# A change to a kernel

A Trainium2 kernel in raw Bass. Each change is traced through the code before it is run; then its result is given, and at the end why.

## The inputs

From the reference program:

~~~python
kernel_name = 'mk_gnn_ffn_d4_gnn_r16_f70b1a'
~~~

The reference program's inputs, by name, type and shape:

~~~text
x: float32 [3125, 256]
src: int32 [103125]
dst: int32 [103125]
edge_attr_64: float32 [103125, 64]
edge_type_8: int32 [103125]
edge_weight: float32 [103125]
node_type_4: int32 [3125]
L0_gnn_w: float32 [256, 256]
L0_gnn_b: float32 [256]
L0_ffn_sW1: float32 [256, 256]
L0_ffn_sb1: float32 [256]
L0_ffn_sW2: float32 [256, 128]
L0_ffn_sb2: float32 [128]
L0_ffn_sW3: float32 [128, 256]
L0_ffn_sb3: float32 [256]
L0_ffn_eW1: float32 [4, 256, 128]
L0_ffn_eb1: float32 [4, 128]
L0_ffn_eW2: float32 [4, 128, 64]
L0_ffn_eb2: float32 [4, 64]
L0_ffn_eW3: float32 [4, 64, 256]
L0_ffn_eb3: float32 [4, 256]
L0_ffn_gW: float32 [256, 4]
L0_ffn_gb: float32 [4]
L1_gnn_k_linears: float32 [4, 256, 256]
L1_gnn_q_linears: float32 [4, 256, 256]
L1_gnn_v_linears: float32 [4, 256, 256]
L1_gnn_a_linears: float32 [4, 256, 256]
L1_gnn_relation_att: float32 [8, 4, 64, 64]
L1_gnn_relation_msg: float32 [8, 4, 64, 64]
L1_gnn_relation_pri: float32 [8, 4]
L1_gnn_skip: float32 [4]
L1_ffn_gamma: float32 [256]
L1_ffn_beta: float32 [256]
L1_ffn_Wr: float32 [256, 8]
L1_ffn_br: float32 [8]
L1_ffn_W1: float32 [8, 256, 512]
L1_ffn_b1: float32 [8, 512]
L1_ffn_W2: float32 [8, 512, 256]
L1_ffn_b2: float32 [8, 256]
L2_gnn_Wq: float32 [256, 256]
L2_gnn_Wk: float32 [256, 256]
L2_gnn_Wv: float32 [256, 256]
L2_gnn_W1: float32 [64, 256]
L2_gnn_b1: float32 [256]
L2_gnn_W2: float32 [256, 8]
L2_gnn_b2: float32 [8]
L2_gnn_Wo: float32 [256, 256]
L2_gnn_bo: float32 [256]
L2_ffn_Wr: float32 [256, 8]
L2_ffn_br: float32 [8]
L2_ffn_ln_g: float32 [8, 256]
L2_ffn_ln_b: float32 [8, 256]
L2_ffn_W1: float32 [8, 256, 1024]
L2_ffn_b1: float32 [8, 1024]
L2_ffn_W2: float32 [8, 1024, 256]
L2_ffn_b2: float32 [8, 256]
L3_gnn_W: float32 [256, 256]
L3_gnn_a_src: float32 [256]
L3_gnn_a_dst: float32 [256]
L3_gnn_bias: float32 [256]
L3_ffn_Wr: float32 [256, 8]
L3_ffn_br: float32 [8]
L3_ffn_W1: float32 [8, 256, 256]
L3_ffn_b1: float32 [8, 256]
L3_ffn_g1: float32 [8, 256]
L3_ffn_be1: float32 [8, 256]
L3_ffn_m1: float32 [8, 256]
L3_ffn_v1: float32 [8, 256]
L3_ffn_W2: float32 [8, 256, 256]
L3_ffn_b2: float32 [8, 256]
L3_ffn_g2: float32 [8, 256]
L3_ffn_be2: float32 [8, 256]
L3_ffn_m2: float32 [8, 256]
L3_ffn_v2: float32 [8, 256]
L3_ffn_Wo: float32 [8, 256, 256]
L3_ffn_bo: float32 [8, 256]
~~~

## The kernel

This version passes the check below. Parts that the changes do not touch are left out, as marked.

~~~python
from contextlib import ExitStack
import numpy as np
import concourse.bass as bass
from concourse import mybir
F32 = mybir.dt.float32
BF16 = mybir.dt.bfloat16
I32 = mybir.dt.int32
ACT = mybir.ActivationFunctionType
ALU = mybir.AluOpType
AX = mybir.AxisListType
P = 128
NODES, EDGES, D = 3125, 103125, 256
KK = D // P
TILES = -(-NODES // P)
NPAD = TILES * P
# ... lines 16 to 18 left out
BATCH = 13
# ... lines 20 to 80 left out
def setup(k):
# ... lines 82 to 90 left out
    k.slot_pens = [nc.dram_tensor(f"slot_pen_{n}", [1, places * P], F32, kind="Internal").ap()
                   for n in ("same", "first", "last")]
# ... lines 93 to 154 left out
def align_edges(k):
# ... lines 156 to 163 left out
    with k.phase() as ph:
# ... lines 165 to 176 left out
        rel, pens = ph.sb("rel", [P, Q, P], BF16), [ph.sb(f"pen_{n}", [P, Q, P]) for n in ("same", "first", "last")]
# ... lines 178 to 392 left out
def edge_tables(k):
    nc, a = k.nc, k.a
    with k.phase() as ph:
# ... lines 396 to 415 left out
        with nc.Block() as block:
# ... lines 417 to 491 left out
            def _(pe):
                pe.sem_inc(hot_free, 2)
                def add(u, first, last):
                    for j in range(BATCH):
                        ins = pe.matmul(degree[:, 0:4 * TILES], hot_lane[:, u, :, j],
                                        tile_w[:, u, :, :, j].rearrange("p n t -> p (n t)"),
                                        start=first and j == 0, stop=last and j == BATCH - 1)
                    return ins
                def turn(i, first=False, last=False):
                    for u in range(2):
                        b = i * 2 + u
                        pe.wait_ge(hot, b + 1)
                        ins = add(u, first and u == 0, last and u == 1)
                        ins.then_inc(summed if last and u == 1 else hot_free, 1)
                turn(0, first=True)
# ... lines 507 to 785 left out
def scatter_sum(k, table, copies):
    nc = k.nc
    with k.phase() as ph:
# ... lines 789 to 792 left out
        earlier = ph.sb("earlier", [P, P])
        lane = ph.sb("lane", [P, 1])
        before = ph.sb("before", [P, 2, BATCH])
# ... lines 796 to 814 left out
        with nc.Block() as block:
            @block.sync
            def _(sp):
                base = sp.alloc_register(ph._name("window_base"))
                def load(i, u):
# ... lines 820 to 824 left out
                    for j in range(BATCH):
# ... lines 826 to 829 left out
                        first = nc.snap(base, min_val=0, max_val=NPAD)
                        sp.dma_start(window[:, u, j, :], table[bass.ds(first, P), :]).then_inc(window_in[u], 16)
# ... lines 832 to 925 left out
            def _(dve):
# ... lines 927 to 935 left out
                with dve.Fori(0, BATCHES // 2) as i:
                    for u in range(2):
# ... lines 938 to 943 left out
                        for j in range(BATCH):
# ... lines 945 to 948 left out
                            ins = dve.scalar_tensor_tensor(junk[:, j, :], others, mine, earlier[:, :], ALU.is_equal,
                                                           ALU.mult, accum_out=before[:, u, j:j + 1])
# ... lines 951 to 953 left out
                        step(dve.tensor_scalar(before[:, u, :], before[:, u, :], 0.0, None, ALU.is_gt))
                        s0 = row_of[:, bass.ds(c, BATCH)]
                        step(dve.tensor_scalar(mixed[:, 0:BATCH], s0, -1.0, lane[:, 0:1], ALU.mult, ALU.add))
                        step(dve.tensor_tensor(mixed[:, 0:BATCH], mixed[:, 0:BATCH], before[:, u, :], ALU.mult))
# ... lines 958 to 993 left out
    def add(self, dve, g):
        k, total = self.k, self.parts[:, g % 2, 0, :, :]
        at = slice(g * UNROLL, (g + 1) * UNROLL)
        if g == 0:
            dve.wait_ge(self.bias_in, 16)
        dve.wait_ge(self.parts_in[g], 16 * SUM_COPIES)
        for m in range(1, SUM_COPIES):
            dve.tensor_tensor(total, total, self.parts[:, g % 2, m, :, :], ALU.add).then_inc(self.summing, 1)
            self.done += 1
            dve.wait_ge(self.summing, self.done)
        for u in range(UNROLL):
            t = g * UNROLL + u
            dve.scalar_tensor_tensor(total[:, u, :], total[:, u, :], k.dinv[:, t:t + 1], self.bias[:, :], ALU.mult, ALU.add
                                     ).then_inc(self.summing, 1)
        self.done += UNROLL
        dve.wait_ge(self.summing, self.done)
        dve.scalar_tensor_tensor(k.x[:, at, :], total, 0.0, k.x[:, at, :], ALU.max, ALU.add).then_inc(self.summing, 1)
        self.done += 1
        dve.wait_ge(self.summing, self.done)
        dve.sem_inc(self.emptied, 1)
def gate_weights(k, logits, gates, experts, kind, bias=None, chosen=None):
    nc = k.nc
    E = experts
# ... lines 1017 to 1256 left out
def assign_slots(k, d, xn, chosen, gates, second_part, out_bias):
    nc = k.nc
    E, NB = d.experts, d.blocks
    with k.phase() as ph:
# ... lines 1261 to 1263 left out
        blocks, block_end, first = (ph.sb(n, [P, E]) for n in ("blocks", "block_end", "first"))
# ... lines 1265 to 1268 left out
        V, NU, HALVES = 2 * TILES, d.units, 32.0
# ... lines 1270 to 1272 left out
        second, empty, node, unused = (ph.sb(n, [P, NU]) for n in ("second", "empty", "node", "unused"))
# ... lines 1274 to 1278 left out
        with nc.Block() as block:
# ... lines 1280 to 1315 left out
            def _(dve):
# ... lines 1317 to 1331 left out
                step(dve.tensor_tensor(first[:, :], block_end[:, :], blocks[:, :], ALU.subtract))
                step(dve.scalar_tensor_tensor(rank[:, :, :], first[:, :].unsqueeze(2).to_broadcast([P, E, TILES]),
# ... lines 1334 to 1370 left out
                step(dve.tensor_scalar(second[:, :], visit_of, HALVES, None, ALU.is_gt))
                step(dve.tensor_scalar(empty[:, :], visit_of, 0.5, None, ALU.is_lt))
                step(dve.scalar_tensor_tensor(node[:, :], second[:, :], -HALVES, visit_of, ALU.mult, ALU.add))
# ... lines 1374 to 1376 left out
                step(dve.scalar_tensor_tensor(node[:, :], second[:, :], float(NPAD), node[:, :], ALU.mult, ALU.add))
                step(dve.tensor_tensor(empty[:, :], empty[:, :], unused[:, :], ALU.mult))
                step(dve.tensor_tensor(d.target[:, :], node[:, :], empty[:, :], ALU.add))
def expert_blocks(k, d, first_part):
    nc = k.nc
    E, C, H, NB = d.experts, d.chunks, d.hidden, d.blocks
# ... lines 1383 to 1572 left out
def attention_pass(k, table, qs, heads, sums, bias=None):
    nc = k.nc
    H, B, HD, NB, U = heads, SLOT_BATCH, D // heads, SLOT_BATCHES, SLOT_UNIT
    W, R, E = H * (HD + 1), B * H, U * P
# ... lines 1577 to 1582 left out
    with k.phase() as ph:
# ... lines 1584 to 1599 left out
        bank = ph.ps("small", [P, 512])
# ... lines 1601 to 1612 left out
        share_in, share_out, change_full, lowered, exp_out = (
            ph.sem(n) for n in ("share_in", "share_out", "change_full", "lowered", "exp_out"))
# ... lines 1615 to 1635 left out
        with nc.Block() as block:
            @block.sync
            def _(sp):
# ... lines 1639 to 1663 left out
                def load(t, first, left):
                    after, second = later(t, 1), later(t, 2)
                    if left > 1:
                        load_rel(second, 0)
                        load_rel(second, 1)
                    if left:
                        load_pens(after)
                    if left > 1 and bias is not None:
                        load_bias(second)
# ... lines 1673 to 1683 left out
            def _(pool):
                def gather(t, first, left):
                    b, u = number(t), t[1]
                    pool.wait_ge(index_staged, b + 1)
                    for g in range(GROUPS):
# ... lines 1689 to 1695 left out
                        if not first:
# ... lines 1697 to 1708 left out
            def _(act):
# ... lines 1710 to 1727 left out
                def batch(t, first, left):
# ... lines 1729 to 1738 left out
                    act.wait_ge(lowered, b + 1)
# ... lines 1740 to 1743 left out
                            for h in range(2):
                                act.wait_ge(rows_in[u * 2 + n][h], both_turns(t, 16 * HALF_U))
                        act.sem_inc(go, 1)
                        stage(later(t, 2))
                    keep_hot(t, 1, 0)
                    keep_hot(t, 1, 1)
                    act.wait_ge(exp_out, b * 2 + 2)
                    for j in range((MADE - 2) * HALF_U, U):
                        for h in range(H):
                            act.activation(messages[:, 1, j, h, 0:HD], rows[:, u * 2 + 1, j, D + h * HD:D + (h + 1) * HD],
                                           ACT.Copy, scale=messages[:, 1, j, h, HD:HD + 1]).then_inc(pieced, 1)
                act.wait_ge(cleared, 5)
                for u in range(2):
                    stage((0, u))
                batches(act, batch)
            @block.tensor
            def _(pe):
                tiles = [pe.alloc_register(ph._name(f"query_tile{n}")) for n in range(2)]
                pe.sem_inc(summed, GROUPS)
                pe.sem_inc(hot_full, 8)
                pe.sem_inc(bias_full, 2)
                pe.wait_ge(cleared, 5)
                def queries(t, g):
                    b, n = number(t), g // (GROUPS // 2)
                    reg = tiles[g % 2]
                    pe.reg_load(reg, k.slot_tile[0:1, bass.ds(b * GROUPS + g, 1)])
                    tile = nc.snap(reg, min_val=0, max_val=TILES - 1)
                    if g % (GROUPS // 2) == 0:
                        pe.wait_ge(spread_full, b * 2 + (n + 3))
                    pe.wait_ge(q_out, b * GROUPS + (g + 1))
                    for r in range(RUN):
                        for m in range(3):
                            ins = pe.matmul(q_ps[g % QUERY_BANKS][:, r, :], spread[:, t[1] * 2 + n, g * RUN % U + r, :],
                                            qs[:, bass.ds(tile, 1), m, :], start=m == 0, stop=m == 2)
                    ins.then_inc(q_full, 1)
                def turn_hot(t, n, h):
                    pe.wait_ge(hot_out, number(t) * 4 + (n * 2 + h + 1))
                    for j in range(HALF_U):
                        ins = pe.matmul(hot_ps[:, j, :], spread[:, t[1] * 2 + n, h * HALF_U + j, :], k.ident_b[:, :],
                                        start=True, stop=True)
                    ins.then_inc(hot_full, 1)
                def add_up(t, g):
                    b, n = number(t), g // (GROUPS // 2)
                    if g * RUN % HALF_U == 0:
                        half = g * RUN // HALF_U
                        pe.wait_ge(hot_out, b * 4 + (half + 2))
                        if half < MADE:
                            pe.wait_ge(weighted, b * MADE + (2 * MADE + half + 1))
                        else:
                            pe.wait_ge(pieced, b * PIECES + (2 * PIECES + (half - MADE + 1) * HALF_PIECES))
                    pe.wait_ge(added, b * GROUPS + (g + 1))
                    for r in range(RUN):
                        j = g * RUN % U + r
                        ins = pe.matmul(sum_ps[g % 2][:, 0:W], hot[:, n, j, :],
                                        messages[:, n, j, :, :].rearrange("p h d -> p (h d)"),
                                        start=r == 0, stop=r == RUN - 1)
                    ins.then_inc(summed, 1)
                def turn_bias(t):
                    b, u = number(t), t[1]
                    pe.wait_ge(rescaled, b)
                    pe.wait_ge(bias_in[u], both_turns(t, 16 * B))
                    pe.sem_inc(turning, 1)
                    pe.transpose(bias_ps, bias_rows[:, u, :], k.ident[0:R, 0:R]).then_inc(bias_full, 1)
                def turn_scores(t):
                    pe.wait_ge(reduced, number(t) * REDUCED + 1)
                    pe.wait_ge(scored, number(t) + 1)
                    pe.sem_inc(turning, 1)
                    pe.transpose(s_ps, sc[:, t[1], :, :].rearrange("p j h -> p (j h)"), k.ident[:, :]).then_inc(s_full, 1)
                def turn_ends(t):
                    pe.wait_ge(scanned, number(t) + 1)
                    pe.sem_inc(turning, 1)
                    pe.transpose(ends_ps[:, 0:R], top[:, P - 1:P], k.ident[0:R, 0:R])
                    pe.transpose(ends_ps[:, R:2 * R], top[:, 0:1], k.ident[0:R, 0:R]).then_inc(ends_full, 1)
                def turn_joins(t):
                    pe.wait_ge(joined, number(t) + 1)
                    pe.sem_inc(turning, 1)
                    for n in range(2):
                        ins = pe.matmul(joins_ps[:, n:n + 1], joins[0:1, n, :, :].rearrange("o i h -> o (i h)"), one[0:1, :],
                                        start=True, stop=True)
                    ins.then_inc(joins_full, 1)
                def spread_change(t):
                    b = number(t)
                    pe.wait_ge(share_out, b + 1)
                    pe.wait_ge(hot_out, b * 4 + 2)
                    pe.sem_inc(turning, 1)
                    pe.matmul(change_ps, hot[0:1, 0, 0, :], share[0:1, :], start=True, stop=False)
                    pe.matmul(change_ps, hot[0:1, 0, 0, :], less[0:1, :], start=False, stop=True).then_inc(change_full, 1)
                def turn_tops(t):
                    pe.wait_ge(topped, number(t) + 2)
                    pe.sem_inc(turning, 1)
                    pe.transpose(top_ps, top[:, :], k.ident[0:R, 0:R]).then_inc(top_full, 1)
                def batch(t, first, left):
                    before, after, second = later(t, -1), later(t, 1), later(t, 2)
                    if not first:
                        add_up(before, 4)
                    turn_hot(t, 0, 0)
                    if not first:
                        add_up(before, 5)
                    turn_hot(t, 0, 1)
                    if left:
                        queries(after, 4)
# ... lines 1845 to 1850 stand in the diff
                    if not first:
# ... lines 1852 to 1859 stand in the diff
                    if left and bias is not None:
                        turn_bias(after)
                    add_up(t, 0)
                    add_up(t, 1)
                    if left > 1:
                        for g in range(4):
                            queries(second, g)
                    add_up(t, 2)
                    if left:
                        turn_scores(after)
                    add_up(t, 3)
                    if left:
                        turn_ends(after)
                for g in range(4):
                    queries((0, 0), g)
                if bias is not None:
                    turn_bias((0, 0))
                for g in range(4, GROUPS):
                    queries((0, 0), g)
                for g in range(4):
                    queries((0, 1), g)
                turn_scores((0, 0))
                turn_ends((0, 0))
                batches(pe, batch)
                for g in range(4, GROUPS):
                    add_up((LAST, TURN - 1), g)
            @block.vector
            def _(dve):
                tiles = [dve.alloc_register(ph._name(f"sum_tile{g}")) for g in range(GROUPS)]
                step, link_step = Chain(dve, chained), Chain(dve, linked)
                links = 4
                dve.sem_inc(spread_full, 2)
                dve.sem_inc(topped, 1)
                dve.sem_inc(q_out, QUERY_BANKS)
                dve.sem_inc(hot_out, 1)
                dve.sem_inc(weighted, 2 * MADE)
                dve.sem_inc(pieced, 2 * PIECES)
                dve.sem_inc(added, 2)
                dve.memset(sums[:, :, :, :], 0.0).then_inc(cleared, 1)
                dve.memset(one[0:1, :], 1.0).then_inc(cleared, 1)
                dve.memset(less[0:1, :], -1.0).then_inc(cleared, 1)
                dve.memset(same[:, P:P + 1], -BIG).then_inc(cleared, 1)
                dve.memset(ends[0:1, :, :, :], -BIG).then_inc(cleared, 1)
                dve.wait_ge(cleared, 5)
                dve.sem_inc(ends_out, 1)
                def spread_out(t, n):
                    dve.wait_ge(rel_in[n], number(t) * 16 + 16)
                    dve.wait_ge(hot_full, number(t) * 4 + (n * 2 + 2))
                    dve.tensor_scalar(spread[:, t[1] * 2 + n, :, :].rearrange("p j e -> p (j e)"), rel[:, n, :],
                                      k.lane_col[:, 0:1], None, ALU.is_equal).then_inc(spread_full, 1)
                def multiply(t, g):
                    unit, half = t[1] * 2 + g * RUN // U, g * RUN % U // HALF_U
                    if g * RUN % HALF_U == 0:
                        dve.wait_ge(rows_in[unit][half], both_turns(t, 16 * HALF_U))
                    dve.wait_ge(q_full, number(t) * GROUPS + (g + 1))
                    keys = rows[:, unit, g * RUN % U:g * RUN % U + RUN, 0:D]
                    dve.tensor_tensor(keys, q_ps[g % QUERY_BANKS][:, :, :], keys, ALU.mult).then_inc(q_out, 1)
                def reduce(t, n, meanwhile=None):
                    b = number(t)
                    dve.wait_ge(q_out, b * GROUPS + ((n + 1) * (GROUPS // 2) + QUERY_BANKS))
                    products = rows[:, t[1] * 2 + n, :, 0:D].rearrange("p j (h d) -> p j h d", h=H)
                    ins = dve.tensor_reduce(sc[:, t[1], n * U:(n + 1) * U, :], products, AX.X, ALU.add)
                    ins.then_inc(scored if n and bias is None else reduced, 1)
                    if meanwhile is not None:
                        for g in range(5, GROUPS):
                            tile_of(meanwhile, g)
                    if n and bias is not None:
                        dve.wait_ge(reduced, b * 2 + 2)
                        dve.wait_ge(bias_full, b + 3)
                        dve.tensor_tensor(sc[:, t[1], :, :], sc[:, t[1], :, :], bias_ps.rearrange("p (j h) -> p j h", h=H), ALU.add
                                          ).then_inc(scored, 1)
                def tile_of(t, g):
                    dve.reg_load(tiles[g], k.slot_tile[0:1, bass.ds(number(t) * GROUPS + g, 1)])
                def add(t, g):
                    b = number(t)
                    tile = nc.snap(tiles[g], min_val=0, max_val=TILES - 1)
                    mine = sums[:, bass.ds(tile, 1), :, :].rearrange("p a h d -> p (a h d)")
                    dve.wait_ge(summed, b * GROUPS + (GROUPS + g + 1))
                    if g == 0:
                        dve.wait_ge(rescaled, b + 1)
                    dve.wait_ge(added, b * GROUPS + (g + 2))
                    dve.tensor_tensor(mine, mine, sum_ps[g % 2][:, 0:W], ALU.add).then_inc(added, 1)
                def scan_chunks(t):
                    b = number(t)
                    step.base, step.n = b, 0
                    dve.wait_ge(pens_in, b * 80 + 80)
                    dve.wait_ge(s_full, b + 1)
                    step(dve.tensor_tensor_scan(top[:, :], same[:, 0:P], s_ps, -BIG, ALU.add, ALU.max))
                    dve.tensor_tensor_scan(top[:, ::-1], same[:, P:0:-1], top[:, ::-1], -BIG, ALU.add, ALU.max
                                           ).then_inc(scanned, 1)
                def join_chunks(t):
                    b = number(t)
                    link_step.base, link_step.n = b * links, 0
                    dve.wait_ge(ends_out, b * 3 + 3)
                    flat = "o n h i -> o (n h i)"
                    link_step(dve.tensor_tensor_scan(merged[0:1, :, :, :].rearrange(flat),
                                                     link[0:1, :, :].rearrange("o n m -> o (n m)"),
                                                     ends[0:1, :, :, :].rearrange(flat), -BIG, ALU.add, ALU.max))
                    for n in range(2):
                        into = joins[0:1, n, ::1 - 2 * n, :]
                        ins = dve.tensor_tensor(into, merged[0:1, n, :, 0:B].rearrange("o h i -> o i h"),
                                                cont[0:1, n, :].unsqueeze(2).to_broadcast([1, B, H]), ALU.add)
                    link_step(ins)
                    dve.sem_inc(joined, 1)
                    link_step(dve.tensor_tensor(newest[0:1, :], joins[0:1, 0, 0, :], merged[0:1, 1, :, B], ALU.max))
                    dve.tensor_tensor(kept[0:1, :], joins[0:1, 0, 0, :], newest[0:1, :], ALU.subtract).then_inc(share_in, 1)
                def raise_tops(t):
                    dve.wait_ge(joins_out, number(t) + 1)
                    link_step(dve.scalar_tensor_tensor(top[:, :], in_first[:, :], joined_in[:, 0:1], top[:, :], ALU.add, ALU.max))
                    assert link_step.n == links
                    dve.scalar_tensor_tensor(top[:, :], in_last[:, :], joined_in[:, 1:2], top[:, :], ALU.add, ALU.max
                                             ).then_inc(topped, 1)
                def lower(t):
                    dve.wait_ge(top_full, number(t) + 1)
                    dve.tensor_tensor(below[:, :, :], sc[:, t[1], :, :], top_ps.rearrange("p (j h) -> p j h", h=H),
                                      ALU.subtract).then_inc(lowered, 1)
                def rescale(t):
                    b = number(t)
                    tile = nc.snap(tiles[0], min_val=0, max_val=TILES - 1)
                    mine = sums[:, bass.ds(tile, 1), :, :].rearrange("p a h d -> p (a h) d")
                    dve.wait_ge(added, b * GROUPS + 2)
                    dve.wait_ge(change_full, b + 1)
                    dve.scalar_tensor_tensor(mine, change_ps.unsqueeze(2).to_broadcast([P, H, HD + 1]), 1.0, mine,
                                             ALU.add, ALU.mult).then_inc(rescaled, 1)
                def weigh(t, n, h):
                    at = slice(h * HALF_U, (h + 1) * HALF_U)
                    if h == 0:
                        dve.wait_ge(exp_out, number(t) * 2 + (n + 1))
                    dve.tensor_tensor(messages[:, n, at, :, 0:HD],
                                      rows[:, t[1] * 2 + n, at, D:2 * D].rearrange("p j (h d) -> p j h d", h=H),
                                      messages[:, n, at, :, HD].unsqueeze(3).to_broadcast([P, HALF_U, H, HD]), ALU.mult
                                      ).then_inc(weighted, 1)
                def batch(t, first, left):
                    before, after, second = later(t, -1), later(t, 1), later(t, 2)
                    if left:
                        spread_out(after, 1)
                        multiply(after, 0)
                    join_chunks(t)
                    if not first:
                        add(before, 4)
                    if left:
                        multiply(after, 1)
                    if not first:
                        add(before, 5)
                    if left:
                        multiply(after, 2)
# ... lines 2006 to 2028 stand in the diff
                    add(t, 0)
                    if left:
                        multiply(after, GROUPS - 1)
                    if MADE > 2:
                        add(t, 1)
                    if left:
                        reduce(after, 1, t)
                    else:
                        for g in range(5, GROUPS):
                            tile_of(t, g)
                    if MADE > 2:
                        weigh(t, 1, 0)
                    else:
                        add(t, 1)
                    add(t, 2)
                    if left:
                        scan_chunks(after)
                    add(t, 3)
                spread_out((0, 0), 0)
                spread_out((0, 0), 1)
                spread_out((0, 1), 0)
                for g in range(GROUPS):
                    multiply((0, 0), g)
                for n in range(2):
                    reduce((0, 0), n)
                scan_chunks((0, 0))
                batches(dve, batch)
                for g in range(4, GROUPS):
                    add((LAST, TURN - 1), g)
                dve.wait_ge(added, NB * GROUPS + 2)
def normalized_sums(k, sums, heads, out):
    HD = D // heads
    with k.phase() as ph:
        share, chained = ph.sb("share", [P, TILES, heads]), ph.sem("chained")
        with k.nc.Block() as block:
            @block.vector
            def _(dve):
                step = Chain(dve, chained)
                step(dve.tensor_scalar(share[:, :, :], sums[:, :, :, HD], 0.5, None, ALU.max))
                step(dve.reciprocal(share[:, :, :], share[:, :, :]))
                for t in range(TILES):
                    ins = dve.tensor_tensor(out[:, t, :].rearrange("p (h d) -> p h d", h=heads), sums[:, t, :, 0:HD],
                                            share[:, t, :].unsqueeze(2).to_broadcast([P, heads, HD]), ALU.mult)
                step(ins)
class TypedWeights:
    def __init__(self, k, ph):
        self.weights = ph.sb("typed_w", [P, 3, TYPES, KK, D])
        self.blocks = ph.sb("relation_blocks", [P, 2, KK, RELS, P])
        self.pri = ph.sb("pri", [P, KK, RELS])
        self.loaded, self.zeroed, self.blocked = ph.sem("typed_loaded"), ph.sem("blocks_zeroed"), ph.sem("blocks_in")
    def clear(self, pool):
        pool.memset(self.blocks[:, :, :, :, :], 0.0).then_inc(self.zeroed, 1)
    def begin(self, sp, a):
        HD = D // L1_HEADS
        sp.dma_start(self.weights[:, :, :, :, :], a["L1_gnn_w"]).then_inc(self.loaded, 16)
        sp.dma_start(self.pri[:, :, :], a["L1_gnn_pri"]).then_inc(self.loaded, 16)
        sp.wait_ge(self.zeroed, 1)
        for n, name in enumerate(("L1_gnn_att", "L1_gnn_msg")):
            for h in range(2):
                at = slice(h * HD, (h + 1) * HD)
                for o in range(KK):
                    sp.dma_start(self.blocks[at, n, o, :, at], a[name][at, o, :, :]).then_inc(self.blocked, 16)
def typed_tables(k, ahead, xn, kinds, qs, table, eps=1e-5):
    nc, a = k.nc, k.a
    HD = D // L1_HEADS
    PAIR = 2 * P
    TURNS = (TILES + 1) // 2
    with k.phase() as ph:
        weights, blocks, pri = ahead.weights, ahead.blocks, ahead.pri
        loaded, blocked = ahead.loaded, ahead.blocked
        U, G = UNROLL, TILES // UNROLL
        stats, mv = ph.sb("stats", [P, TILES, 6]), ph.sb("mv", [P, TILES, 2])
        std, shift = ph.sb("std", [P, TILES]), ph.sb("shift", [P, TILES])
        counted, aggregated, spreads, rooted, inverse, scaled, normal = (
            ph.sem(n) for n in ("counted", "aggregated", "spreads", "rooted", "inverse", "scaled", "normal"))
        ring = ph.sb("tile_ring", [P, 2, D])
        diag = ph.sb("diag", [P, 2, TYPES, P])
        masked = ph.sb("masked", [P, KK, TYPES, PAIR])
        kvT = ph.sb("kvT", [P, 2, KK, PAIR])
        stage = ph.sb("stage", [P, 2, RELS, 2, D])
# ... lines 2109 to 2389 left out
def gat_pass(k, table, dst_scores, sums):
    nc = k.nc
    B, NB, U = SLOT_BATCH, SLOT_BATCHES, SLOT_UNIT
    W, E = D + 2, U * P
# ... lines 2394 to 2396 left out
    with k.phase() as ph:
# ... lines 2398 to 2415 left out
        bank = ph.ps("small", [P, 512])
# ... lines 2417 to 2427 left out
        share_in, share_out, change_full, lowered, exp_out = (
            ph.sem(n) for n in ("share_in", "share_out", "change_full", "lowered", "exp_out"))
# ... lines 2430 to 2448 left out
        with nc.Block() as block:
            @block.sync
            def _(sp):
# ... lines 2452 to 2467 left out
                def load(t, first, left):
# ... lines 2469 to 2480 left out
            def _(pool):
                def gather(t, first, left):
                    b, u = number(t), t[1]
                    pool.wait_ge(index_staged, b + 1)
                    for g in range(GROUPS):
                        n, h = g // 4, g // 2 % 2
                        pool.wait_ge(summed, b * GROUPS + (g + 1))
                        if not first:
# ... lines 2489 to 2502 left out
            def _(act):
# ... lines 2504 to 2511 left out
                def weigh(t, i):
                    b, n = number(t), i // 2
                    act.wait_ge(hot_full, b * HALVES + (2 * HALVES + i + 1))
                    if i % 2 == 0:
                        act.wait_ge(summed, b * GROUPS + (GROUPS + (n + 1) * (GROUPS // 2)))
                    for j in range(HALF_U):
                        at = i * HALF_U + j
                        ins = act.activation(hot[:, n, at % U, :], hot_ps[i][:, j, :], ACT.Copy, scale=weights[:, at:at + 1])
                    ins.then_inc(hot_out, 1)
# ... lines 2521 to 2524 left out
                def batch(t, first, left):
# ... lines 2526 to 2534 left out
                    act.wait_ge(lowered, b + 1)
                    act.activation(weights[:, :], below[:, :], ACT.Exp).then_inc(exp_out, 1)
                    act.wait_ge(exp_out, b + 1)
                    weigh(t, 0)
                    weigh(t, 1)
# ... lines 2540 to 2545 left out
                    weigh(t, 2)
                    weigh(t, 3)
# ... lines 2548 to 2552 left out
            def _(pe):
# ... lines 2554 to 2613 left out
                def turn_tops(t):
                    pe.wait_ge(topped, number(t) + 2)
                    pe.sem_inc(turning, 1)
                    pe.transpose(top_ps, top[:, :], k.ident[0:B, 0:B]).then_inc(top_full, 1)
                def batch(t, first, left):
                    before, after = later(t, -1), later(t, 1)
                    if not first:
                        add_up(before, 4)
                    turn_ends(t)
                    if not first:
                        add_up(before, 5)
                    turn_hot(t, 2)
                    turn_joins(t)
                    if not first:
                        add_up(before, 6)
                    spread_change(t)
                    if not first:
                        add_up(before, 7)
                    turn_hot(t, 3)
                    turn_tops(t)
# ... lines 2634 to 2654 left out
            def _(dve):
# ... lines 2656 to 2673 left out
                def spread_out(t, n):
                    dve.wait_ge(rel_in[n], number(t) * 16 + 16)
                    dve.wait_ge(hot_full, number(t) * HALVES + (n + 1) * (HALVES // 2))
                    dve.tensor_scalar(spread[:, t[1] * 2 + n, :, :].rearrange("p j e -> p (j e)"), rel[:, n, :],
                                      k.lane_col[:, 0:1], None, ALU.is_equal).then_inc(spread_full, 1)
# ... lines 2679 to 2698 left out
                def tile_of(t, g):
                    dve.reg_load(tiles[g], k.slot_tile[0:1, bass.ds(number(t) * GROUPS + g, 1)])
                def add(t, g):
                    b = number(t)
                    tile = nc.snap(tiles[g], min_val=0, max_val=TILES - 1)
                    mine = sums[:, bass.ds(tile, 1), :].rearrange("p a w -> p (a w)")
                    dve.wait_ge(summed, b * GROUPS + (2 * GROUPS + g + 1))
                    if g == 0:
                        dve.wait_ge(rescaled, b + 1)
                    dve.wait_ge(added, b * GROUPS + (g + 2))
                    dve.tensor_tensor(mine, mine, sum_ps[g % 2][:, 0:W], ALU.add).then_inc(added, 1)
# ... lines 2710 to 2736 left out
                def lower(t):
                    dve.wait_ge(top_full, number(t) + 1)
                    dve.tensor_tensor(below[:, :], sc[:, :], top_ps, ALU.subtract).then_inc(lowered, 1)
                def rescale(t):
                    b = number(t)
                    tile = nc.snap(tiles[0], min_val=0, max_val=TILES - 1)
                    mine = sums[:, bass.ds(tile, 1), :].rearrange("p a w -> p (a w)")
                    dve.wait_ge(added, b * GROUPS + 2)
                    dve.wait_ge(change_full, b + 1)
                    dve.scalar_tensor_tensor(mine, change_ps.to_broadcast([P, W]), 1.0, mine, ALU.add, ALU.mult
                                             ).then_inc(rescaled, 1)
                def batch(t, first, left):
                    before, after, second = later(t, -1), later(t, 1), later(t, 2)
                    if left:
                        spread_out(after, 1)
                    if not first:
                        add(before, 4)
                    join_chunks(t)
                    if not first:
                        add(before, 5)
                        add(before, 6)
                    raise_tops(t)
                    if not first:
                        add(before, 7)
                    if left > 1:
                        spread_out(second, 0)
                    tile_of(t, 0)
                    tile_of(t, 1)
                    lower(t)
                    rescale(t)
                    for g in range(2, GROUPS):
                        tile_of(t, g)
# ... lines 2769 to 2776 left out
                spread_out((0, 0), 0)
                spread_out((0, 0), 1)
                spread_out((0, 1), 0)
# ... lines 2780 to 2895 left out
def layer3_ffn(k):
    nc, a = k.nc, k.a
    E, C = 8, len(EXPERTS3.chunks)
# ... lines 2899 to 3051 left out
~~~

## The check

Each version is built for the chip and then run in the instruction-level simulator with its race detector on. The run must end, and the outputs must be finite and agree with the reference within bounds. A version can fail by a data race, a semaphore race, a deadlock, NaN or inf, wrong values, a read of memory that it has not written, or a refusal by the build. The simulator fills memory that was never written with NaN and refuses most reads of bytes that still belong to an earlier tile.

## Change 1, to the kernel above

~~~diff
--- before.py
+++ after.py
@@ -1845,6 +1845,7 @@
                     turn_joins(t)
                     if not first:
                         add_up(before, 6)
+                    turn_tops(t)
                     if left:
                         queries(after, 5)
                     spread_change(t)
@@ -1852,8 +1853,6 @@
                         add_up(before, 7)
                     if left:
                         queries(after, 6)
-                    turn_tops(t)
-                    if left:
                         queries(after, 7)
                     turn_hot(t, 1, 0)
                     turn_hot(t, 1, 1)
@@ -2006,23 +2005,21 @@
                     raise_tops(t)
                     if left:
                         multiply(after, 3)
+                    tile_of(t, 0)
                     if not first:
                         add(before, 6)
+                    lower(t)
+                    if left > 1:
+                        spread_out(second, 0)
+                    weigh(t, 0, 0)
+                    weigh(t, 0, 1)
+                    if not first:
+                        add(before, 7)
+                    rescale(t)
                     if left:
                         reduce(after, 0)
-                    tile_of(t, 0)
-                    tile_of(t, 1)
-                    tile_of(t, 2)
-                    lower(t)
-                    if not first:
-                        add(before, 7)
-                    if left > 1:
-                        spread_out(second, 0)
-                    rescale(t)
-                    weigh(t, 0, 0)
-                    weigh(t, 0, 1)
-                    tile_of(t, 3)
-                    tile_of(t, 4)
+                    for g in range(1, 5):
+                        tile_of(t, g)
                     if left:
                         for g in range(4, GROUPS - 1):
                             multiply(after, g)
~~~

### Trace

1. The hunks, in order.
 - PE `batch`, first hunk: `turn_tops(t)` is added after `add_up(before, 6)`, ahead of `queries(after, 5)` and `spread_change(t)`. It touches `top_ps`, `topped` and `top_full`.
 - PE, second hunk: the old `turn_tops(t)` after `queries(after, 6)` goes, and its `if left:` merges, so `queries(after, 7)` follows directly.
 - DVE `batch`: `tile_of(t, 0)` moves before `add(before, 6)`. `lower`, `spread_out(second, 0)`, both `weigh(t, 0, ·)` and `add(before, 7)` come before `rescale`. `reduce(after, 0)` moves behind `rescale`. `tile_of` 1 to 4 form a loop.

2. Registers: is a tile number overwritten early? `add(before, 6)` and `add(before, 7)` use `tiles[6]` and `tiles[7]`, loaded in the previous batch by `for g in range(5, GROUPS)`. `tiles[0]` was last used by `add(before, 0)`. `rescale` reads `tiles[0]` after the new load. `tiles[4]` is reloaded after `add(before, 4)`, and 1 to 4 are loaded before `add(t, 1)`. Each `nc.snap` is taken after its load, so this is sound.

3. Deadlock: can the new PE order stall? `turn_tops` waits `topped >= b + 2`; DVE starts it at 1, so `raise_tops(t)` must finish. It needs `joins_out`, which follows `turn_joins`, issued earlier, plus `add(before, 5)` and `multiply(after, 2)`, whose matmuls were also issued earlier. For b=1, `add(before, 6)` needs `add_up(before, 6)`, ahead of `turn_tops`. `lower` needs `top_full`; `add(before, 7)` needs PE past `spread_change`, whose waits are `share_out` and `hot_out`. In the old order these were met before `turn_tops` and hence before `lower`, so they cannot depend on it. `spread_out(second, 0)` needs `hot_full` 4b+10: the initial 8, 4b from earlier batches and the two `turn_hot(t, 0, ·)`. No cycle shows.

4. Sums: does `rescale` meet `add(before, 7)`? Its wait `added, b * GROUPS + 2` counts the 2 initial increments and all adds through `before`. At b=1 that is 10, reached only after `add(before, 7)`; the wait closes the question.

5. `weigh(t, 0, ·)` now runs before `rescale`. It waits `exp_out >= 2b + 1`, and the earlier readers of `messages[:, 0]`, `add_up(before, 0..3)`, were waited on by DVE's adds in the previous batch. `reduce(after, 0)` writes `sc[:, after[1]]`, while `lower` read `sc[:, t[1]]`; `multiply(after, 0..3)` is awaited through `q_out`. These hold.

6. The small PSUM region: may `spread_change` write while `lower` reads? `bank = ph.ps("small", [P, 512])` is one full 2 KiB fp32 bank. The views' definitions are left out, but `turn_bias` waiting on `rescaled` shows a PE write held for a reader of `change_ps`, which fits several views in that bank. Both `top_ps` and `change_ps` span 128 partitions, so all quadrants coincide.

7. Old order for b=0: PE wrote `change_ps`, then `top_ps` with `top_full`. DVE waited `top_full >= 1` in `lower`, and only then ran `rescale`. PE matmuls complete in program order, so both writes preceded both reads. The next write to the region waits on `rescaled` or on the later `scored`.

8. New order for b=0: `turn_tops` raises `top_full` to 1; DVE runs `lower`, reading `top_ps`. PE goes on through `queries(after, 5)` to `spread_change`, with `pe.wait_ge(share_out, 1)` and `pe.wait_ge(hot_out, 2)`. Is either raised after `lower`? `share_out` derives from `share_in`, raised in `join_chunks`, earlier. `hot_out` starts at 1, and the old order needed this value before `turn_tops`. Step 3 thus also shows that neither carries `lowered`. `queries(after, 5)` waits on `q_out`, also met before the old `turn_tops`. `pe.sem_inc(turning, 1)` is an increment, not a wait. Nothing orders DVE's read before PE's write.

9. The Trainium skill's PSUM page states that a TensorE write and a VectorE read on one bank × quadrant collide even at disjoint columns. The overlap is open in every batch.

10. Joins side: `turn_tops` follows `topped`, which follows `joins_out`, so the `joins_ps` reader is done. That neighbour is closed.

11. Ranking: the unordered pair `spread_change` write against `lower` read is met in the first batch. No deadlock or unwritten read competes. The residual doubt is the unprinted view definitions. The forecast is a data race as a PSUM bank conflict.

Verdict before the run: it fails with a data race (chance of passing: 10 in 100).

### Result

The version failed with a data race.

~~~text
PsumBankConflict: PSUM bank conflict (core 0): PE WRITE(small_405) and the earlier DVE READ(small_405) both use PSUM bank 7, partitions 0-31, and nothing orders them: the earlier instruction is DVE instruction #3095 and engine PE is only synchronized with DVE instructions through #3093.
Prior Instruction I-8895 : DVE TensorTensor wait:S[top_full_438]>=1 out=[dt.float32@below_max_382_set:[[64, 128], [1, 64]]] in=[dt.float32@sc_381_set:[[128, 128], [1, 64]], dt.float32@small_405_set+128:[[512, 128], [1, 64]]] op=AluOpType.subtract  update:S[lowered_442]++1
Current Instruction I-7219 :  PE Matmult out=[dt.float32@small_405_set+2:[[512, 128], [1, 4]]] in=[dt.float32@share_395_set:[[4, 1], [1, 4]], dt.float32@hot_379_set:[[2048, 1], [1, 128]]] start_tensor_calc=True stop_tensor_calc=False tile_size=(32, 128) tile_position=(0, 0) 
~~~

## Trying a fix

Step 8 found it: `spread_change` (I-7219, PE write of `small_405`, bank 7) is unordered against `lower` (I-8895, DVE #3095), PE knowing DVE only through #3093. A repair must make the PE wait for `lowered` of this batch before its matmul, keeping the early `turn_tops`.

~~~diff
--- before.py
+++ after.py
@@ -1825,4 +1825,5 @@
                     b = number(t)
                     pe.wait_ge(share_out, b + 1)
+                    pe.wait_ge(lowered, b + 1)
                     pe.wait_ge(hot_out, b * 4 + 2)
                     pe.sem_inc(turning, 1)
~~~

`lower` raises `lowered` once per batch, so `b + 1` orders its read before the PE write. No cycle shows: before `lower`, DVE needs `add_up(before, 6)`, `turn_tops` and queries issued earlier, while `add(before, 7)` and `rescale` come after it. Later PE writes to the bank wait on `rescaled` or `scored`. The left-out uses of `turning` and the ACT stream are the remaining risk, since the order of two `turning` increments changed. Chance of passing: 85 in 100.

The patched version passed the check.

The run confirms that the wait on `lowered` clears the conflict and that neither the left-out ACT stream nor `turning` blocks it; the patched version was not run on a chip. The patch cures the fault and keeps the early `turn_tops`, giving up the overlap of `lower` with `spread_change` and with the PE work queued behind that wait. The forecast's "Later PE writes to the bank wait on `rescaled` or `scored`" is too wide: the next batch's `turn_tops`, whose view the message places in this bank, waits on `topped`. DVE raises it after `rescale` in its program order, so that write is ordered too. Which views share the bank rested partly on left-out lines.

## Why change 1 failed

The deciding rule is the Trainium skill's PSUM page: two engines that access one bank and quadrant at the same time collide even at disjoint columns. On a chip, by that page, an overlap raises `PSUM_COLLISION` and can corrupt the read. Before the change, `spread_change` stood ahead of `turn_tops` on PE, so its matmuls had completed before `top_full` let `lower` start.

The trace in hindsight. The forecast was right, and step 8 decided it. Step 6 rested on the left-out view definitions and inferred one shared bank from `ph.ps("small", [P, 512])` and the wait on `rescaled`; the message's two `small_405` operands settle that doubt. Step 7 correctly names what protected the old order. The printed wait `top_full_438]>=1` fits step 11's first batch.

To carry over. When a PE write that signals a reader is moved ahead of another PE write in the same PSUM bank and quadrant, check that something orders the later write after that reader's completion, even where the columns are disjoint.
